# A change to a kernel

A Trainium2 kernel in Tile. Each change is traced through the code before it is run; then its result is given, and at the end why.

## The inputs

The reference program's inputs, by name, type and shape:

~~~text
x: float32 [8, 256, 512]
fside_S2_0: float32 [256]
ctx_2048: float32 [8, 256, 512]
mask_BxSx4224_bf0: bool [8, 256, 1056]
L0_attn_Wq: float32 [512, 512]
L0_attn_Wk: float32 [128, 512]
L0_attn_Wv: float32 [128, 512]
L0_attn_Wo: float32 [512, 512]
L0_attn_lambda_q1: float32 [16]
L0_attn_lambda_k1: float32 [16]
L0_attn_lambda_q2: float32 [16]
L0_attn_lambda_k2: float32 [16]
L0_attn_ln_w: float32 [32]
L0_xattn_k: float32 [32, 512]
L0_ffn_gate_up_proj: float32 [8, 704, 512]
L0_ffn_down_proj: float32 [8, 512, 352]
L0_ffn_router_w: float32 [8, 512]
L1_attn_w_qkv: float32 [1536, 512]
L1_attn_w_o: float32 [512, 512]
L1_xattn_wq: float32 [512, 512]
L1_xattn_wk: float32 [512, 512]
L1_xattn_wv: float32 [512, 512]
L1_xattn_wo: float32 [512, 512]
L1_ffn_W_gate: float32 [16, 512]
L1_ffn_W_qkv: float32 [1536, 512]
~~~

## The kernel

This version passes the check below. Parts that the changes do not touch are left out, as marked.

~~~python
# ... lines 1 to 4 stand in the diff
from concourse import mybir
from concourse._compat import with_exitstack
from concourse.masks import make_identity
F32 = mybir.dt.float32
BF16 = mybir.dt.bfloat16
AF = mybir.ActivationFunctionType
ALU = mybir.AluOpType
AX = mybir.AxisListType
PSUM = bass.MemoryType.PSUM
P = 128
B, S, D = 8, 256, 512
NT = B * S // P
TPG = 4
NG = NT // TPG
GT = TPG * P
KB = D // P
EPS = 1e-5
FAR = 1.0e30
H0, HD0 = 16, 16
LAMBDA_INIT = 0.8 - 0.6 * math.exp(-0.3 * 12)
H1, HD1 = 16, 32
NHEAD = 8
NH = S // NHEAD
E, FF = 8, 352
FCH = [(0, 128), (128, 128), (256, 96)]
KPAD = 128 + D
NB = 2 * B * S // P + E - 1
NS = 2 * B * S // P + E // 2
# ... lines 33 to 38 stand in the diff
    xin = a["x"].rearrange("b s d -> (b s) d").rearrange("(t p) d -> p t d", p=P)
    cin = a["ctx_2048"].rearrange("b s d -> (b s) d").rearrange("(t p) d -> p t d", p=P)
    xout = out.rearrange("b s d -> (b s) d").rearrange("(t p) d -> p t d", p=P)
    const = ctx.enter_context(tc.tile_pool(name="const", bufs=1))
    small = ctx.enter_context(tc.tile_pool(name="small", bufs=4))
    def x_tiles(pool):
        return [pool.tile([P, D], F32, tag=f"x{t}", name=f"x{t}") for t in range(NT)]
    rt = ctx.enter_context(tc.tile_pool(name="m_rt", bufs=1))
    x = []
    x_first = ExitStack()
    x.extend(x_tiles(x_first.enter_context(tc.tile_pool(name="xa", bufs=1))))
# ... lines 50 to 53 left out
    ident = const.tile([P, P], F32, tag="ident", name="ident")
    make_identity(nc, ident)
    ident_b = const.tile([P, P], BF16, tag="ident_b", name="ident_b")
    nc.vector.tensor_copy(ident_b, ident)
    pick = const.tile([P, 32], F32, tag="pick", name="pick")
    nc.vector.tensor_reduce(pick, ident.rearrange("p (s j) -> p j s", s=4), AX.X, ALU.add)
    ones_v = const.tile([P, 32], F32, tag="ones_v", name="ones_v")
    nc.gpsimd.memset(ones_v, 1.0)
    neg_half = const.tile([P, H1], F32, tag="neg_half", name="neg_half")
    nc.gpsimd.memset(neg_half, -0.5)
    dram = ctx.enter_context(tc.tile_pool(name="dram", bufs=1, space=bass.MemoryType.DRAM))
    filters = dram.tile([NH, P, KPAD], F32, tag="filters", name="filters")
    xd = dram.tile([NT, P, D], F32, tag="xd", name="xd")
# ... lines 67 to 72 stand in the diff
            nc.sync.dma_start(
                out=filters[h : h + n],
                in_=a["L0_xattn_k"][h : h + n].unsqueeze(1).broadcast_to([n, P, KPAD]),
            )
    def toeplitz(h):
        flat = filters[h].rearrange("m c -> (m c)")[KPAD - D :]
        return flat.rearrange("(m c) -> m c", c=KPAD - 1)[:, :D]
    flip = [0]
    def evacuate(dst, src):
# ... lines 82 to 86 left out
    def wait_for(ins, name, reason):
        tc.add_manual_dep(
# ... lines 89 to 91 left out
            reason=reason,
        )
    def load_w(slot, at, src, cols, behind=None):
        view = slot[:, at : at + KB * cols].rearrange("p (k c) -> p k c", k=KB)
        ins = nc.sync.dma_start(out=view, in_=src.rearrange("(k p) c -> p k c", p=P))
        if behind:
            wait_for(ins.ins, behind, "not among the tokens' transfers")
# ... lines 99 to 103 left out
    def moments(mv, src):
        st = small.tile([P, 6], F32, tag="bn_st", name="bn_st")
        nc.vector.bn_stats(out=st, in_=src)
        nc.vector.bn_aggr(out=mv, in_=st)
    def norm_later(dst, src, later=lambda f: f()):
# ... lines 109 to 117 left out
    def transpose(psum, dst, src, tag="tr"):
        pt = psum.tile([P, KB, P], F32, tag=tag, name="pt")
        for k in range(KB):
            nc.tensor.transpose(pt[:, k, :], src[:, k * P : (k + 1) * P], ident)
        evacuate(dst, pt)
    def project(ps, lhsT, rhs, n=KB):
        for k in range(n):
            nc.tensor.matmul(ps, lhsT=lhsT(k), rhs=rhs(k), start=(k == 0), stop=(k == n - 1))
    MM, TR = 0.86, 0.45
    def product_steps(tile, lhsT, rhs, done):
        ps = []
        def step(k):
            if k == 0:
                ps.append(tile())
            nc.tensor.matmul(
                ps[0], lhsT=lhsT(k), rhs=rhs(k), start=(k == 0), stop=(k == KB - 1)
            )
            if k == KB - 1:
                done(ps[0])
        return [(MM, lambda k=k: step(k)) for k in range(KB)]
    def turned(pools, dst, src, tag="mm"):
        pt = pools.tile([P, KB, P], F32, tag=tag, name="pt")
# ... lines 140 to 150 stand in the diff
        r = work.tile([P, D], F32, tag="row", name="res", bufs=3)
        nc.vector.tensor_tensor(r, ps, x[t], ALU.add)
        at(1, "mid", norm_later(x[t], r, lambda f: at(0, "end", f)))
    class Pipeline:
        def __init__(self):
            self.steps = []
        def push(self, *stages):
            self.steps.append(list(stages))
            for step in reversed(self.steps):
                step.pop(0)()
            self.steps = [step for step in self.steps if step]
# ... lines 162 to 166 left out
    def diff_attention():
# ... lines 168 to 170 left out
        wk = load_w(w, 2048, a["L0_attn_Wk"], P)
        wq_in = load_w(w, 0, a["L0_attn_Wq"], D)
        wv = load_w(w, 2560, a["L0_attn_Wv"], P)
        wo = w[:, 3072:5120].rearrange("p (k c) -> p k c", k=KB)
# ... lines 175 to 190 left out
        wq = w[:, 5120:7168].rearrange("p (k c) -> p k c", k=KB)
# ... lines 192 to 199 left out
        half = const.tile([P, 2], F32, tag="half", name="half")
# ... lines 201 to 223 left out
            qT = work.tile([P, KB, GT], F32, tag="qT", name="qT")
# ... lines 225 to 229 left out
                    ps.append(pools.tile([P, TPG, P], F32, tag="mm", name="ps_v"))
# ... lines 231 to 247 left out
                        lambda: pools.tile([P, GT], F32, tag="mm", name="ps_k"),
# ... lines 249 to 293 left out
                ps = pools.tile([P, 2, 4], F32, tag="mm", name="ps_ss")
# ... lines 295 to 303 left out
                at(0, "end", lambda: nc.gpsimd.tensor_tensor(rr, rr, neg_half[:, :8], ALU.pow))
# ... lines 305 to 307 left out
                pt = pools.tile([P, 2, P], F32, tag="mm", name="pt_rr")
# ... lines 309 to 322 left out
        last = []
# ... lines 324 to 336 left out
                ps = pools.tile([P, H0], F32, tag="mm", name="ps_ss")
# ... lines 338 to 344 left out
                    wide[i] = work.tile([P, H0, 32], F32, tag="wide", name="wide")
# ... lines 346 to 354 left out
                pt = pools.tile([P, KB, P], F32, tag="mm", name="pt_rr")
# ... lines 356 to 363 left out
                at(1, "fill", out_tile(work, pools, t0 + i, yT, at))
# ... lines 365 to 370 left out
    def long_conv(router, load_experts, xh, ch, ps_t, meanwhile):
        skip = a["fside_S2_0"]
        with ExitStack() as st:
            work = st.enter_context(
                tc.tile_pool(name="c_work", bufs=2, side="right", reuse_waits="tile")
            )
            psum = st.enter_context(tc.tile_pool(name="c_ps", bufs=6, space=PSUM))
# ... lines 378 to 383 left out
            def turn(t):
                transpose(ps_t, xh[t % 2][:, :, t // 2, :], x[t])
# ... lines 386 to 397 left out
                kv = work.tile([P, KB, B, NHEAD, NHEAD], F32, tag="kv", name="kv")
# ... lines 399 to 448 left out
    def first_max(pool, p, n, iota, val, onehot):
        m = p.shape[1]
        shape = [P, m, n]
        nc.vector.tensor_reduce(val, p, AX.X, ALU.max)
        c = pool.tile(shape, F32, tag="fm", name="fm")
        nc.vector.tensor_tensor(c, p, val.unsqueeze(2).broadcast_to(shape), ALU.is_equal)
        nc.vector.tensor_tensor(c, c, iota.unsqueeze(1).broadcast_to(shape), ALU.mult)
        at = pool.tile([P, m], F32, tag="fm_at", name="fm_at")
        nc.vector.tensor_reduce(at, c, AX.X, ALU.min)
        nc.vector.tensor_tensor(
            onehot,
            iota.unsqueeze(1).broadcast_to(shape),
            at.unsqueeze(2).broadcast_to(shape),
            ALU.is_equal,
        )
    def softmax_small(pool, p, n):
        m = p.shape[1]
        shape = [P, m, n]
        mx = pool.tile([P, m], F32, tag="sm_mx", name="sm_mx")
        nc.vector.tensor_reduce(mx, p, AX.X, ALU.max)
        nc.vector.tensor_tensor(p, p, mx.unsqueeze(2).broadcast_to(shape), ALU.subtract)
        nc.scalar.activation(p, p, AF.Exp)
        nc.vector.tensor_reduce(mx, p, AX.X, ALU.add)
        nc.vector.reciprocal(mx, mx)
        nc.vector.tensor_tensor(p, p, mx.unsqueeze(2).broadcast_to(shape), ALU.mult)
    def index_row(pool, n, name):
        r = pool.tile([P, n], F32, tag=name, name=name)
        nc.gpsimd.iota(
            r,
            pattern=[[1, n]],
            base=-n,
            channel_multiplier=0,
            allow_small_or_imprecise_dtypes=True,
        )
        return r
    def experts(rt):
        wide = ExitStack()
# ... lines 486 to 506 left out
        idx = index_row(rt, E, "idx_e")
        before = rt.tile([P, P], F32, tag="before", name="before")
        ones = rt.tile([P, P], F32, tag="ones_m", name="ones_m")
        base = rt.tile([P, E], F32, tag="base", name="base")
        taken = rt.tile([P, PH, E], F32, tag="taken", name="taken")
        v12 = rt.tile([P, 2, NT], F32, tag="v12", name="v12")
        slots = rt.tile([P, 2, NT], mybir.dt.int32, tag="slots", name="slots")
# ... lines 514 to 591 left out
                def choose():
                    norm(PH - 1)
                    lg = rt.tile(shape, F32, tag="lg", name="lg", bufs=2)
                    nc.vector.tensor_tensor(
                        lg,
                        mv[:, :, 0:1].broadcast_to(shape),
                        csum.unsqueeze(1).broadcast_to(shape),
                        ALU.mult,
                    )
                    nc.vector.tensor_tensor(lg, raw, lg, ALU.subtract)
                    nc.vector.tensor_tensor(
                        lg, lg, rstd.unsqueeze(2).broadcast_to(shape), ALU.mult
                    )
                    softmax_small(rt, lg, E)
                    first_max(rt, lg, E, idx, v1, o1)
                    nc.vector.scalar_tensor_tensor(lg, o1, -2.0, lg, ALU.mult, ALU.add)
                    first_max(rt, lg, E, idx, v2, o2)
                    nc.vector.tensor_tensor(o, o1, o2, ALU.add)
                    for i in range(1, PH):
                        nc.vector.tensor_tensor(
                            taken[:, i, :], taken[:, i - 1, :], o[:, i - 1, :], ALU.add
                        )
                def send():
                    ps = ps_t.tile(shape, F32, tag="tr", name="ps_pl")
                    nc.tensor.matmul(ps, lhsT=before, rhs=o, start=True, stop=False)
                    nc.tensor.matmul(ps, lhsT=ones, rhs=taken, start=False, stop=True)
                    place = rt.tile(shape, F32, tag="place", name="place", bufs=2)
                    nc.vector.tensor_tensor(
                        place, ps, base.unsqueeze(1).broadcast_to(shape), ALU.add
                    )
                    for j, oj in enumerate((o1, o2)):
                        nc.vector.tensor_tensor(oj, oj, place, ALU.mult)
                        sj = rt.tile([P, PH], F32, tag="sj", name="sj", bufs=2)
                        nc.vector.tensor_reduce(sj, oj, AX.X, ALU.add)
                        nc.vector.tensor_copy(slots[:, j, half:NT:2], sj)
                    why = "every token has its own slots"
                    for i, t in enumerate(tiles):
                        for j in range(2):
                            ins = nc.gpsimd.indirect_dma_start(
                                out=xs[:, :],
                                out_offset=bass.IndirectOffsetOnAxis(
                                    ap=slots[:, j, t : t + 1], axis=0
                                ),
                                in_=xn[i],
                                in_offset=None,
                            )
                            for group in ("dispatch0", "dispatch1"):
                                tc.declare_no_dep(ins.ins, group=group, reason=why)
                            tc.add_to_no_dep_group(f"dispatch{half}", ins.ins)
                            if half == 0:
                                sent.append(ins.ins.name)
# ... lines 643 to 700 left out
            ex = rt.tile([P, NB], F32, tag="ex", name="ex")[:, :count]
# ... lines 702 to 705 left out
            row = rt.tile([P, NB], F32, tag="row", name="row_b")[:, :count]
# ... lines 707 to 737 left out
        def blocks(ps_t, buffers, late_tokens, meanwhile):
            with ExitStack() as st:
                late = st.enter_context(tc.tile_pool(name="m_dn", bufs=1, side="right", reuse_waits="tile"))
                work = st.enter_context(tc.tile_pool(name="m_work", bufs=2, side="right", reuse_waits="tile"))
                psum = st.enter_context(tc.tile_pool(name="m_ps", bufs=2, space=PSUM))
                xb, behind = {}, []
                why = "made on the chip by a minimum with the last one"
                def load(b):
                    half = int(b >= NE)
                    n = b - half * NE
                    e = nc.values_load(
                        tables["ex", half][0:1, n : n + 1],
                        engines=(mybir.EngineType.PE,),
                        min_val=0,
                        max_val=E - 1,
                        skip_runtime_bounds_check_because=why,
                    )
                    row = nc.values_load(
                        tables["row", half][0:1, n : n + 1],
                        engines=(mybir.EngineType.SP,),
                        min_val=0,
                        max_val=E * ROWS - P,
                        skip_runtime_bounds_check_because=why,
                    )
                    to = buffers[b % len(buffers)]
                    ins = nc.sync.dma_start(out=to, in_=xs[bass.ds(row, P), :])
                    if half == 0:
                        tc.declare_no_dep(
                            ins.ins,
                            group="dispatch1",
                            reason="all slots of these blocks are of tokens of the first half",
                        )
                        for name in sent:
                            wait_for(ins.ins, name, "the tokens of the first half")
                    xb[b] = e, row, to
# ... lines 773 to 783 left out
                def turn(b):
                    xT[b] = work.tile([P, KB, P], F32, tag="xT", name="xT_b")
                    if b < NE:
                        turned(ps_t, xT[b], xb[b][2], "tr")
                    else:
                        transpose(ps_t, xT[b], xb[b][2])
# ... lines 790 to 873 left out
                count = nc.values_load(
                    tables["count"][0:1, 0:1],
                    min_val=0,
                    max_val=NB - NE,
                    skip_runtime_bounds_check_because="a count of blocks",
# ... lines 879 to 890 left out
        def combine(t, buffers):
# ... lines 892 to 894 left out
            def load():
                nc.sync.dma_start(out=x[t], in_=xd[t])
                for j in range(2):
                    nc.gpsimd.indirect_dma_start(
                        out=y[j],
                        out_offset=None,
                        in_=ys[:, :],
                        in_offset=bass.IndirectOffsetOnAxis(ap=slots[:, j, t : t + 1], axis=0),
                    )
            def add(later=lambda f: f()):
                for j in range(2):
                    nc.vector.scalar_tensor_tensor(
                        x[t], y[j], v12[:, j, t : t + 1], x[t], ALU.mult, ALU.add
# ... lines 908 to 914 stand in the diff
            mybir.EngineType.DVE,
            mybir.EngineType.Activation,
            mybir.EngineType.Pool,
        }
        with ExitStack() as st:
            work = st.enter_context(tc.tile_pool(name=f"{name}_work", bufs=2))
            ps_sc = st.enter_context(tc.tile_pool(name=f"{name}_sc", bufs=1, space=PSUM))
            ps_pv = st.enter_context(tc.tile_pool(name=f"{name}_pv", bufs=1, space=PSUM))
            pools = st.enter_context(tc.tile_pool(name=f"{name}_ps", bufs=3, space=PSUM))
            st.enter_context(tc.manual_schedule(engines=engines))
            neg, terms = [], []
            for i in range(2):
                neg.append(work.tile([P, 3, 4, upb], F32, tag=f"neg{i}", name="neg", bufs=1))
# ... lines 928 to 938 left out
            def maxima(u):
                g, b, c = unit(u)
                q, k, _ = groups[g]
                ps = ps_sc.tile([P, 4, D], F32, tag="sc", name="ps_q")
                block = ps[:, :, : 3 * P].rearrange("p s (j k) -> p s j k", j=3)
                for j, (i, keys) in enumerate(((0, 0), (1, 1), (1, 0))):
                    for s in range(4):
                        rows = slice(32 * s, 32 * s + 32)
# ... lines 947 to 953 left out
                d = work.tile([P, 3, 4, P], F32, tag="rows", name="rows", bufs=1 if name == "s" else 2)
# ... lines 955 to 979 left out
            def turn(n):
                ps = pools.tile([P, 2, P], F32, tag="mm", name="ps_n")
                for i in range(2):
                    for s in range(4):
                        nc.tensor.matmul(
                            ps[32 * s : 32 * s + 32, i, :],
                            lhsT=terms[n % 2][:, i, s, :],
                            rhs=ident_b,
                            start=True,
                            stop=True,
                        )
                negT[n] = work.tile([P, S], BF16, tag="negT", name="negT")
                nc.scalar.copy(negT[n], ps.rearrange("p i c -> p (i c)"))
# ... lines 993 to 995 left out
                ps = ps_sc.tile([P, 4, D], F32, tag="sc", name="ps_k")
# ... lines 997 to 1030 left out
            def products(u):
# ... lines 1032 to 1034 left out
                late = u >= units - upb
# ... lines 1036 to 1048 left out
                first = p[:, 0:3:2] if late else p[:, 0:4:3]
# ... lines 1050 to 1062 left out
                if gather:
                    gather(work, pools, at, yT[u // upb], u // upb, c, ps[:, 0, :], r)
                else:
                    nc.vector.tensor_tensor(yT[u // upb][:, c, :], ps[:, 0, :], r, ALU.mult)
            upg = 2 * upb
            units = upg * NG
            wait = upb + 1
            lag = wait + 1
            now = [0]
            events = {}
# ... lines 1073 to 1079 stand in the diff
                    events.setdefault((now[0] + slots, place), []).append(f)
            def happen(place):
                for f in events.pop((now[0], place), []):
                    f()
            def fill(budget):
                while budget > 0.3:
                    if not current:
                        if after and after[0][0] <= now[0]:
                            due[0] = units + 99
                            current.extend(after.pop(0)[1])
# ... lines 1090 to 1102 left out
            def need(slot):
# ... lines 1104 to 1169 left out
    def feature_block(pools, r, xT, w, at, c, scale=1.0):
        cs = slice(at + c * P, at + (c + 1) * P)
        return product_steps(
            lambda: pools.tile([P, GT], F32, tag="mm", name="ps_f"),
            lambda k: w[:, k, cs],
            lambda k: xT[0][:, k, :],
            lambda ps: nc.scalar.mul(r[:, c, :], ps, scale),
        )
    def token_block(pools, xT, w, at, ti, done):
        return product_steps(
            lambda: pools.tile([P, D], F32, tag="mm", name="ps_t"),
            lambda k: xT[0][:, k, ti * P : (ti + 1) * P],
            lambda k: w[:, k, at : at + D],
            done,
        )
    def out_block(pools, yT, i, w, done):
        return product_steps(
            lambda: pools.tile([P, D], F32, tag="mm", name="ps_o"),
# ... lines 1188 to 1195 left out
    def self_attention(wqkv, wo, arrive):
        for steps in zip(*[arrive(t) for t in range(TPG)]):
            for f in steps:
                f()
        def prepare(work, pools, g, at, here):
            qT = work.tile([P, KB, GT], F32, tag="qT", name="qT")
# ... lines 1202 to 1207 left out
            if g + 1 < NG:
                for ti in range(TPG):
                    load, add, norm = arrive((g + 1) * TPG + ti)
                    first = max(0, 2 * KB * g - 1 + ti)
# ... lines 1212 to 1214 left out
            for ti in range(TPG):
                need.append(
                    (
                        5 + ti // 2 * (4 if g == NG - 1 else 2),
                        token_block(
                            pools, xT, wqkv, 2 * D, ti,
                            lambda ps, ti=ti: nc.scalar.copy(v[:, ti, :], ps),
# ... lines 1222 to 1241 left out
    def quadrants(m):
        return [[m[:, 2 * j : 2 * j + 2, i * S : (i + 1) * S] for j in range(2)] for i in range(2)]
    def seven_weights(work, w, eng):
        (a11, a12), (a21, a22) = quadrants(w)
        sums = [work.tile([P, 2, S], F32, tag="ws", name="ws", bufs=9) for _ in range(3)]
        eng.tensor_tensor(sums[0], a21, a22, ALU.add)
        eng.tensor_tensor(sums[1], sums[0], a11, ALU.subtract)
        eng.tensor_tensor(sums[2], a12, sums[1], ALU.subtract)
        eng.tensor_tensor(a21, a11, a21, ALU.subtract)
# ... lines 1251 to 1262 stand in the diff
            rows, cols = (tokens, weights) if token_major else (weights, tokens)
            for i in range(2):
                project(
                    ps[:, i, :],
                    lambda k: rows[n][:, k, i * P : (i + 1) * P],
                    lambda k: cols[n][:, k, :],
                    n=2,
                )
# ... lines 1271 to 1288 stand in the diff
            sc, sm = [], []
            def scores():
                for i in range(2):
                    ps = ps_s.tile([P, 2 * S], F32, tag="sc", name="ps_x")
                    q = lambda k: qT[:, k, q0 + i * P : q0 + (i + 1) * P]
                    project(ps[:, :S], q, lambda k: ctxT[:, k, :])
                    project(ps[:, S:], q, lambda k: kT[:, k, q0 : q0 + S])
                    mx = small.tile([P, 1], F32, tag="xmx", name="xmx")
                    nc.vector.tensor_reduce(mx, ps, AX.X, ALU.max, negate=True)
                    nc.vector.tensor_scalar(mx, mx, scale, None, ALU.mult)
                    sc.append(work.tile([P, 2 * S], F32, tag="sc", name="sc_x"))
                    sm.append(small.tile([P, 1], F32, tag="xsm", name="xsm"))
                    nc.scalar.activation(sc[i], ps, AF.Exp, bias=mx, scale=scale, accum_out=sm[i])
                    nc.vector.reciprocal(sm[i], sm[i])
            def products():
# ... lines 1304 to 1306 left out
                yT.append(work.tile([P, KB, S], F32, tag="yT", name="yT_x", bufs=1))
                for f in range(0, KB, 2):
                    po = pools.tile([P, 2, S], F32, tag="pv", name="po_x", bufs=2)
                    for i in range(2):
                        cols = slice((f + i) * P, (f + i + 1) * P)
                        project(
# ... lines 1313 to 1315 left out
                        )
                    nc.scalar.copy(yT[0][:, f : f + 2, :], po)
            def out():
                for i in range(2):
                    ps = pools.tile([P, D], F32, tag="mm", name="ps_o")
                    project(
# ... lines 1322 to 1328 stand in the diff
            return scores, products, out
        with ExitStack() as st:
            work = st.enter_context(tc.tile_pool(name="x_work", bufs=2))
            pools = st.enter_context(tc.tile_pool(name="x_ps", bufs=4, space=PSUM))
            ps_s = st.enter_context(tc.tile_pool(name="x_pss", bufs=2, space=PSUM))
            wq7 = seven_weights(work, wq, nc.vector)
            wk7 = seven_weights(work, wk, nc.gpsimd)
            wv7 = seven_weights(work, wv, nc.gpsimd)
            pipe = Pipeline()
            for g in range(NG):
                ctxs = []
                for n in range(2 * g, 2 * g + 2):
                    cx = work.tile([P, 2, D], F32, tag="cx", name="cx_x")
                    nc.sync.dma_start(out=cx, in_=cin[:, 2 * n : 2 * n + 2, :])
                    ctxT = work.tile([P, KB, S], F32, tag="ctxT", name="ctxT_x")
                    nc.sync.dma_start(out=ctxT, in_=ctx_d[:, :, n * S : (n + 1) * S])
                    ctxs.append((cx, ctxT))
                xT = work.tile([P, KB, GT], F32, tag="xT", name="xT", bufs=1)
                for ti in range(TPG):
                    transpose(pools, xT[:, :, ti * P : (ti + 1) * P], x[g * TPG + ti], "mm")
                x7 = seven_tokens(work, xT)
                qT = work.tile([P, KB, GT], F32, tag="qT", name="qT", bufs=1)
# ... lines 1351 to 1359 stand in the diff
                for n, (cx, ctxT) in zip(range(2 * g, 2 * g + 2), ctxs):
                    pipe.push(*batch(work, pools, ps_s, n, qT, kT, v, cx, ctxT))
            pipe.flush()
    def routed_weights(w):
# ... lines 1364 to 1442 stand in the diff
                ps = pools.tile([P, KB, P], F32, tag="mm", name="ps_y")
                for k in range(KB):
                    nc.tensor.transpose(ps[:, k, :], yT[:, k, i * P : (i + 1) * P], ident)
                add_norm_later(work, t, ps.rearrange("p k d -> p (k d)"), at)
                at(1, "mid", lambda: nc.sync.dma_start(out=xout[:, t, :], in_=x[t]))
            for i in range(2):
# ... lines 1449 to 1455 stand in the diff
        pool = st_self.enter_context(
            tc.tile_pool(name="w_self", bufs=1, side="right", reuse_waits="tile")
        )
        w = pool.tile([P, 2 * half], F32, tag="w", name="w_l1a")
        with ExitStack() as st_blocks:
            pool = st_blocks.enter_context(
                tc.tile_pool(name="c_half", bufs=1, side="right", reuse_waits="tile")
            )
            first = pool.tile([P, 2 * half], F32, tag="first", name="first_h")
            ps_t = st_blocks.enter_context(tc.tile_pool(name="c_pst", bufs=2, space=PSUM))
# ... lines 1466 to 1486 left out
        x[:] = x_tiles(ctx.enter_context(tc.tile_pool(name="xb", bufs=1)))
        st_cross = ExitStack()
        pool = st_cross.enter_context(tc.tile_pool(name="w_cross", bufs=1))
        w_x = pool.tile([P, 8192], F32, tag="w", name="w_l1x")
        w_cross = []
        def arrive(t):
            load, add, norm = combine(t, w_x)
            def last():
                norm()
                if t == NT - 1:
# ... lines 1497 to 1507 stand in the diff
    "ctx_2048",
    "L0_attn_lambda_q1",
    "L0_attn_lambda_k1",
    "L0_attn_lambda_q2",
    "L0_attn_lambda_k2",
    "L0_attn_ln_w",
# ... lines 1514 to 1551 left out
~~~

## The check

Each version is built for the chip and then run in the instruction-level simulator with its race detector on. The run must end, and the outputs must be finite and agree with the reference within bounds. A version can fail by a data race, a semaphore race, a deadlock, NaN or inf, wrong values, a read of memory that it has not written, or a refusal by the build. The simulator fills memory that was never written with NaN and refuses most reads of bytes that still belong to an earlier tile. Tile gives a tile its slot at its first write; tiles of one tag take their slots in the order in which the code first writes them, while other ready work may be reordered; a deadlock over slots is found when the kernel is built.

## Change 1, to the kernel above

~~~diff
--- before.py
+++ after.py
@@ -1,4 +1,5 @@
 import math
+from bisect import insort
 from contextlib import ExitStack
 import concourse.bass as bass
 import concourse.tile as tile
@@ -33,6 +34,7 @@
 ROWS = B * S + P
 PH = NT // 2
 NE = (PH * 2 * P - E * (P - 1) - 1) // P + 1
+NKB = PH + H1 - 1
 @with_exitstack
 def decoder_kernel(ctx: ExitStack, tc: tile.TileContext, a: dict, out: bass.AP):
     nc = tc.nc
@@ -67,6 +69,7 @@
     xs = dram.tile([E * ROWS, D], F32, tag="xs", name="xs")
     ys = dram.tile([E * ROWS, D], F32, tag="ys", name="ys")
     ctx_d = dram.tile([P, KB, B * S], F32, tag="ctx_d", name="ctx_d")
+    kv_d = [dram.tile([NKB * P, 2 * HD1], F32, tag=f"kv{i}", name=f"kv{i}") for i in range(2)]
     def spread_filters():
         n = NH // 4
         for h in range(0, NH, n):
@@ -140,11 +143,11 @@
         for k in range(KB):
             nc.tensor.transpose(pt[:, k, :], src[:, k * P : (k + 1) * P], ident)
         nc.scalar.copy(dst, pt)
-    def turned_group(work, pools, g):
+    def turned_group(work, pools, g, tag="xT"):
         xT = []
         def step(ti):
             if ti == 0:
-                xT.append(work.tile([P, KB, GT], F32, tag="xT", name="xT", bufs=1))
+                xT.append(work.tile([P, KB, GT], F32, tag=tag, name="xT", bufs=1))
             turned(pools, xT[0][:, :, ti * P : (ti + 1) * P], x[g * TPG + ti])
         return xT, [(0, [(TR, lambda ti=ti: step(ti))]) for ti in range(TPG)]
     def add_norm_later(work, t, ps, at):
@@ -908,7 +911,7 @@
                     )
                 norm.append(norm_later(x[t], x[t], later))
             return load, add, lambda: norm[0]()
-        return clear_slots, load_experts, load_gu_last, router, blocks, combine, wide
+        return clear_slots, load_experts, load_gu_last, router, blocks, combine, wide, (before, ones)
     def causal_attention(name, prepare, finish, upb=KB, gather=None):
         engines = {
             mybir.EngineType.PE,
@@ -1073,7 +1076,9 @@
             queue, after, current = [], [], []
             due = [0]
             def at(slots, place, f):
-                if place == "fill":
+                if place == "due":
+                    at(slots, "start", lambda: insort(queue, f, key=lambda piece: piece[0]))
+                elif place == "fill":
                     after.append((now[0] + slots, f))
                     after.sort(key=lambda piece: piece[0])
                 else:
@@ -1251,12 +1256,12 @@
         return a11, a12, sums[1], a21, a22, sums[0], sums[2]
     def seven_tokens(work, xT):
         (b11, b21), (b12, b22) = quadrants(xT)
-        t = work.tile([P, 4, 2, S], F32, tag="ts", name="ts", bufs=1)
+        t = work.tile([P, 3, 2, S], F32, tag="ts", name="ts", bufs=1)
         nc.vector.tensor_tensor(t[:, 0], b12, b11, ALU.subtract)
-        nc.gpsimd.tensor_tensor(t[:, 2], b22, b12, ALU.subtract)
         nc.vector.tensor_tensor(t[:, 1], b22, t[:, 0], ALU.subtract)
-        nc.vector.tensor_tensor(t[:, 3], b21, t[:, 1], ALU.subtract)
-        return b11, b21, t[:, 1], t[:, 2], t[:, 3], t[:, 0], b22
+        nc.gpsimd.tensor_tensor(b12, b22, b12, ALU.subtract)
+        nc.vector.tensor_tensor(t[:, 2], b21, t[:, 1], ALU.subtract)
+        return b11, b21, t[:, 1], b12, t[:, 2], t[:, 0], b22
     def seven_products(work, pools, weights, tokens, dst, token_major=False):
         def product(n):
             ps = pools.tile([P, 2, S], F32, tag="mm", name="ps_7")
@@ -1271,18 +1276,19 @@
             return ps
         def part(name):
             return work.tile([P, 2, S], F32, tag=name, name=name, bufs=1)
-        p1, u2, u3 = part("p1"), part("u2"), part("u3")
+        p1, u2 = part("p1"), part("u2")
         add = lambda out, ps, other: nc.vector.tensor_tensor(out, ps, other, ALU.add)
         nc.scalar.copy(p1, product(0))
         add(dst(0, 0), product(1), p1)
         add(u2, product(2), p1)
+        u3 = part("p1")
         add(u3, product(3), u2)
         add(dst(1, 0), product(4), u3)
         ps = product(5)
         add(dst(1, 1), ps, u3)
         add(u2, ps, u2)
         add(dst(0, 1), product(6), u2)
-    def cross_attention(wq, wk, wv, wo):
+    def cross_attention(wq, wk, wv, wo, half):
         scale = D**-0.5
         def batch(work, pools, ps_s, n, qT, kT, v, cx, ctxT):
             q0 = n % 2 * S
@@ -1322,7 +1328,7 @@
                         ps, lambda k: yT[0][:, k, i * P : (i + 1) * P], lambda k: wo[:, k, :]
                     )
                     t = 2 * n + i
-                    r = work.tile([P, D], F32, tag="row", name="res")
+                    r = work.tile([P, D], F32, tag="row", name="res", bufs=3)
                     nc.vector.scalar_tensor_tensor(r, ps, sm[i], x[t], ALU.mult, ALU.add)
                     layernorm(x[t], r)
             yT = []
@@ -1351,9 +1357,27 @@
                 q = quadrants(qT)
                 seven_products(work, pools, wq7, x7, lambda i, l: q[l][i])
                 pipe.flush()
+                if g == NG - 1:
+                    steps = half.blocks(work, pools, evacuate)
+                    for f in steps[: NKB // 2]:
+                        f()
                 kT = work.tile([P, KB, GT], F32, tag="kT", name="kT", bufs=1)
                 k = quadrants(kT)
                 seven_products(work, pools, wk7, x7, lambda i, l: k[l][i])
+                if 0 < g < NG - 1:
+                    for ti in range(TPG):
+                        xt = work.tile([P, KB, P], F32, tag="xT_b", name="xT_g")
+                        transpose(pools, xt, x[(g - 1) * TPG + ti], "mm")
+                        half.gate(pools, (g - 1) * TPG + ti, lambda k: xt[:, k, :])
+                if g == NG - 2:
+                    half.choose()
+                    half.places(pools)
+                    half.send(range(PH))
+                if g == NG - 1:
+                    for f in steps[NKB // 2 :]:
+                        f()
+                    for t in range(PH):
+                        half.gather(t)
                 v = work.tile([P, TPG, D], F32, tag="v", name="v_x", bufs=1)
                 vq = quadrants(v)
                 seven_products(work, pools, wv7, x7, lambda i, l: vq[i][l], True)
@@ -1364,79 +1388,207 @@
         return load_w(w, 0, a["L1_ffn_W_qkv"], 3 * D), load_w(
             w, 3 * D * KB, a["L1_ffn_W_gate"], H1
         )
-    def routed_attention(wqkv, wg):
-        idx = index_row(const, H1, "idx_h")
+    class Heads:
+        def __init__(self, pool, counting, wqkv, wg, first, kv):
+            self.pool, self.first, self.kv, self.wg = pool, first, kv, wg
+            self.before, self.ones = counting
+            self.w = wqkv[:, :, D:].rearrange("p k (a h d) -> p k h a d", a=2, d=HD1)
+            self.logits = pool.tile([P, PH, H1], F32, tag="logits", name="logits")
+            self.top = pool.tile([P, PH], F32, tag=f"top{first}", name="top")
+            self.slots = pool.tile([P, PH], mybir.dt.int32, tag=f"slots{first}", name="slots_h")
+            self.heads = pool.tile([P, NKB], mybir.dt.int32, tag=f"heads{first}", name="i_head")
+            self.rows = kv_d[first // PH]
+        def tile(self, shape, name):
+            return self.pool.tile([P, *shape], F32, tag=name, name=name)
+        def gate(self, pools, t, xT):
+            ps = pools.tile([P, H1], F32, tag="mm", name="ps_g")
+            project(ps, xT, lambda k: self.wg[:, k, :])
+            nc.vector.tensor_copy(self.logits[:, t - self.first, :], ps)
+        def choose(self):
+            self.ind = self.tile([PH, H1], "ind")
+            softmax_small(self.pool, self.logits, H1)
+            first_max(self.pool, self.logits, H1, idx_h, self.top, self.ind)
+            self.taken = self.tile([PH, H1], "taken_h")
+            nc.vector.memset(self.taken[:, 0, :], 0.0)
+            for i in range(1, PH):
+                nc.vector.tensor_tensor(
+                    self.taken[:, i, :], self.taken[:, i - 1, :], self.ind[:, i - 1, :], ALU.add
+                )
+            self.all = self.tile([H1], "all_h")
+            nc.vector.tensor_tensor(
+                self.all, self.taken[:, PH - 1, :], self.ind[:, PH - 1, :], ALU.add
+            )
+        def places(self, pools):
+            ps = pools.tile([P, PH + 1, H1], F32, tag="mm", name="ps_pl")
+            nc.tensor.matmul(ps[:, PH, :], lhsT=self.ones, rhs=self.all, start=True, stop=True)
+            nc.tensor.matmul(ps[:, :PH, :], lhsT=self.before, rhs=self.ind, start=True, stop=False)
+            nc.tensor.matmul(ps[:, :PH, :], lhsT=self.ones, rhs=self.taken, start=False, stop=True)
+            shape = [P, H1, PH]
+            c = self.tile([NKB, H1], "c_h").rearrange("p b h -> p (b h)")[:, : H1 * PH].rearrange("p (m n) -> p m n", n=PH)
+            n = self.tile([H1], "n_h")
+            nc.vector.tensor_copy(n, ps[:, PH, :])
+            nc.vector.tensor_tensor(
+                c,
+                n.unsqueeze(2).broadcast_to(shape),
+                full_h.unsqueeze(1).broadcast_to(shape),
+                ALU.is_gt,
+            )
+            nb = self.tile([H1], "nb_h")
+            nc.vector.tensor_reduce(nb, c, AX.X, ALU.add)
+            shape = [P, H1, H1]
+            c = self.tile([NKB, H1], "c_h").rearrange("p b h -> p (b h)")[:, : H1 * H1].rearrange("p (m n) -> p m n", n=H1)
+            nc.vector.tensor_tensor(c, nb.unsqueeze(1).broadcast_to(shape), upto, ALU.mult)
+            end = self.tile([H1], "end_h")
+            nc.vector.tensor_reduce(end, c, AX.X, ALU.add)
+            base = self.tile([H1], "base_h")
+            nc.vector.tensor_tensor(base, end, nb, ALU.subtract)
+            nc.vector.tensor_scalar(base, base, float(P), None, ALU.mult)
+            place = self.tile([PH, H1], "place_h")
+            nc.vector.tensor_tensor(
+                place, ps[:, :PH, :], base.unsqueeze(1).broadcast_to([P, PH, H1]), ALU.add
+            )
+            nc.vector.tensor_tensor(place, place, self.ind, ALU.mult)
+            slot = self.tile([PH], "slot_h")
+            nc.vector.tensor_reduce(slot, place, AX.X, ALU.add)
+            nc.vector.tensor_copy(self.slots, slot)
+            shape = [P, NKB, H1]
+            c = self.tile([NKB, H1], "c_h").rearrange("p b h -> p (b h)")[:, : NKB * H1].rearrange("p (m n) -> p m n", n=H1)
+            nc.vector.tensor_tensor(
+                c,
+                end.unsqueeze(1).broadcast_to(shape),
+                blk_h.unsqueeze(2).broadcast_to(shape),
+                ALU.is_le,
+            )
+            ex = self.tile([NKB], "ex_h")
+            nc.vector.tensor_reduce(ex, c, AX.X, ALU.add)
+            nc.vector.tensor_scalar(ex, ex, float(H1 - 1), None, ALU.min)
+            nc.vector.tensor_copy(self.heads, ex)
+        def send(self, tiles):
+            for i in tiles:
+                ins = nc.gpsimd.indirect_dma_start(
+                    out=xs[:, :],
+                    out_offset=bass.IndirectOffsetOnAxis(ap=self.slots[:, i : i + 1], axis=0),
+                    in_=x[self.first + i],
+                    in_offset=None,
+                )
+                if self.first == 0:
+                    tc.declare_no_dep(ins.ins, group="heads", reason="every token has its own slot")
+                    tc.add_to_no_dep_group("heads", ins.ins)
+        def blocks(self, work, pools, copy):
+            xb, xT, out = {}, {}, []
+            def load(b):
+                if b < NKB:
+                    xb[b] = work.tile([P, D], F32, tag="row", name="xb_h", bufs=3)
+                    nc.sync.dma_start(out=xb[b], in_=xs[b * P : (b + 1) * P, :])
+            def turn(b):
+                if b < NKB:
+                    pt = pools.tile([P, KB, P], F32, tag="mm", name="pt_h")
+                    for k in range(KB):
+                        nc.tensor.transpose(pt[:, k, :], xb[b][:, k * P : (k + 1) * P], ident)
+                    xT[b] = work.tile([P, KB, P], F32, tag="xT_b", name="xT_h")
+                    copy(xT[b], pt)
+                    del xb[b]
+                    load(b + 3)
+            def step(b):
+                if b == 0:
+                    for i in range(3):
+                        load(i)
+                    turn(0)
+                turn(b + 1)
+                e = nc.values_load(
+                    self.heads[0:1, b : b + 1],
+                    engines=(mybir.EngineType.PE,),
+                    min_val=0,
+                    max_val=H1 - 1,
+                    skip_runtime_bounds_check_because="made on the chip by a minimum with the last one",
+                )
+                if b % 8 == 0:
+                    out.append(pools.tile([P, 8, 2, HD1], F32, tag="mm", name="ps_kv"))
+                xT_b = xT.pop(b)
+                for k in range(KB):
+                    nc.tensor.matmul(
+                        out[-1][:, b % 8],
+                        lhsT=xT_b[:, k, :],
+                        rhs=self.w[:, k, bass.ds(e, 1)],
+                        start=(k == 0),
+                        stop=(k == KB - 1),
+                    )
+                n = b % 8 + 1
+                if n == 8 or b == NKB - 1:
+                    y = work.tile([P, 8, 2 * HD1], F32, tag="sc", name="kv_b")
+                    copy(y[:, :n], out.pop()[:, :n].rearrange("p b a d -> p b (a d)"))
+                    rows = self.rows[(b + 1 - n) * P : (b + 1) * P, :]
+                    nc.sync.dma_start(out=rows.rearrange("(b p) c -> p b c", p=P), in_=y[:, :n])
+            return [lambda b=b: step(b) for b in range(NKB)]
+        def gather(self, t):
+            i = t - self.first
+            nc.gpsimd.indirect_dma_start(
+                out=self.kv[:, t, :],
+                out_offset=None,
+                in_=self.rows[:, :],
+                in_offset=bass.IndirectOffsetOnAxis(ap=self.slots[:, i : i + 1], axis=0),
+            )
+    def routed_attention(wqkv, wg, halves, kv):
         def prepare(work, pools, g, at, here):
             qT = work.tile([P, KB, GT], F32, tag="qT", name="qT")
             kT = work.tile([P, GT], F32, tag="kT1", name="kT1")
             v = work.tile([P, TPG, HD1], F32, tag="v1", name="v1_r")
-            k4 = work.tile([P, TPG, 4, HD1], F32, tag="k4", name="k4")
-            ind = work.tile([P, TPG, H1], F32, tag="ind", name="ind")
-            itop = work.tile([P, TPG, H1], F32, tag="itop", name="itop")
-            def gates():
-                ps = pools.tile([P, TPG, H1], F32, tag="mm", name="ps_g")
-                for ti in range(TPG):
-                    project(
-                        ps[:, ti, :],
-                        lambda k: xT[0][:, k, ti * P : (ti + 1) * P],
-                        lambda k: wg[:, k, :],
-                    )
-                gate = work.tile([P, TPG, H1], F32, tag="gate", name="gate")
-                nc.vector.tensor_copy(gate, ps)
-                softmax_small(work, gate, H1)
-                top = work.tile([P, TPG], F32, tag="top", name="top")
-                first_max(work, gate, H1, idx, top, ind)
+            tiles = slice(g * TPG, (g + 1) * TPG)
+            half = halves[g // 2]
+            def keys_turned():
+                rows = kv[:, tiles, :]
+                k4 = work.tile([P, TPG, 4, HD1], F32, tag="k4", name="k4")
+                shape = [P, TPG, 4, HD1]
+                nc.scalar.copy(k4, rows[:, :, :HD1].unsqueeze(2).broadcast_to(shape))
+                top = half.top[:, g % 2 * TPG : (g % 2 + 1) * TPG]
                 nc.vector.tensor_tensor(
-                    itop, ind, top.unsqueeze(2).broadcast_to([P, TPG, H1]), ALU.mult
-                )
-            def chosen(dst, ps, by):
-                sel = work.tile([P, H1, HD1], F32, tag="sel", name="sel")
-                nc.vector.tensor_tensor(
-                    sel,
-                    ps.rearrange("p (h d) -> p h d", d=HD1),
-                    by.unsqueeze(2).broadcast_to([P, H1, HD1]),
-                    ALU.mult,
-                )
-                nc.vector.tensor_reduce(dst, sel.rearrange("p h d -> p d h"), AX.X, ALU.add)
-            def key(ti, ps):
-                k = k4[:, ti]
-                chosen(k[:, 0, :], ps, ind[:, ti, :])
-                nc.vector.tensor_copy(k[:, 1:4, :], k[:, 0:1, :].broadcast_to([P, 3, HD1]))
-            def keys_turned():
+                    v, rows[:, :, HD1:], top.unsqueeze(2).broadcast_to([P, TPG, HD1]), ALU.mult
+                )
                 pt = pools.tile([P, TPG, P], F32, tag="mm", name="pt_k")
                 for ti in range(TPG):
                     nc.tensor.transpose(
                         pt[:, ti, :], k4[:, ti].rearrange("p r d -> p (r d)"), ident
                     )
                 nc.scalar.copy(kT, pt.rearrange("p t q -> p (t q)"))
-            xT, need = turned_group(work, pools, g)
-            need.append((0, [(0.8, gates)]))
+            if g < 2:
+                xT, need = turned_group(work, pools, g)
+            else:
+                xT, need = late[g], []
             need.append((0, feature_block(pools, qT, xT, wqkv, 0, 0, HD1**-0.5)))
-            for ti in range(TPG):
-                need.append(
-                    (0, token_block(pools, xT, wqkv, D, ti, lambda ps, ti=ti: key(ti, ps)))
-                )
-            for c in range(1, 3):
-                need.append((0, feature_block(pools, qT, xT, wqkv, 0, c, HD1**-0.5)))
-            need.append((0, [(TR, keys_turned)]))
-            for c in range(3, KB):
+            keys = [(TR, keys_turned)]
+            if g < 2:
+                need.append((0, keys))
+            else:
+                at(2 * KB * g - 1 - here, "due", (2 * KB * g, keys))
+            for c in range(1, KB):
                 need.append((c, feature_block(pools, qT, xT, wqkv, 0, c, HD1**-0.5)))
-            for ti in range(TPG):
-                need.append(
-                    (
-                        5 + ti // 2 * (4 if g == NG - 1 else 2),
-                        token_block(
-                            pools, xT, wqkv, 2 * D, ti,
-                            lambda ps, ti=ti: chosen(v[:, ti, :], ps, itop[:, ti, :]),
-                        ),
-                    )
-                )
+            if g == 0:
+                half = halves[1]
+                for n in range(2, NG):
+                    late[n], turns = turned_group(work, pools, n, f"xT{n}")
+                    for ti, (_, steps) in enumerate(turns):
+                        t = n * TPG + ti
+                        tokens = lambda k, n=n, ti=ti: late[n][0][:, k, ti * P : (ti + 1) * P]
+                        gate = lambda t=t, tokens=tokens: half.gate(pools, t, tokens)
+                        need.append((n + ti // 2, steps + [(0.2, gate)]))
+                at(4, "mid", half.choose)
+                at(5, "fill", [(0.4, lambda: half.places(pools))])
+                for i in range(PH):
+                    at(6 + i // 2, ("mid", "end")[i % 2], lambda i=i: half.send([i]))
+                steps = half.blocks(work, pools, nc.scalar.copy)
+                for i in range(4):
+                    piece = [(1.0, f) for f in steps[NKB * i // 4 : NKB * (i + 1) // 4]]
+                    at(10, "due", (11 + i, piece))
+                for i in range(PH):
+                    at(14 + i // TPG, "end", lambda i=i: half.gather(PH + i))
+            need.sort(key=lambda piece: piece[0])
             return (
                 need,
                 lambda rows, c, at, n: qT[rows, c, at : at + n],
                 lambda rows, c, at, n: kT[rows, at : at + n],
                 lambda k, h: v[:, k, :],
             )
+        late = {}
         def finish(work, pools, t0, yT, at):
             def out(i):
                 t = t0 + i
@@ -1449,7 +1601,7 @@
                 at(1, "fill", [(TR, lambda i=i: out(i))])
             return 2 * TR
         causal_attention("r", prepare, finish)
-    clear_slots, load_experts, load_gu_last, router, blocks, combine, wide = experts(rt)
+    clear_slots, load_experts, load_gu_last, router, blocks, combine, wide, counting = experts(rt)
     diff_attention()
     with ExitStack() as st_self:
         half = B * P * KB
@@ -1497,11 +1649,37 @@
                     w_cross.extend(cross_weights(w_x))
             return load, add, last
         self_attention(*w_self, arrive)
-    with tc.tile_pool(name="w_routed", bufs=1, side="right") as pool:
+    with ExitStack() as st:
+        pool = st.enter_context(tc.tile_pool(name="w_routed", bufs=1, side="right"))
         w_routed = routed_weights(pool.tile([P, 6400], F32, tag="w", name="w_l1f"))
-        cross_attention(*w_cross)
+        pool = st.enter_context(tc.tile_pool(name="h_rt", bufs=1, side="right"))
+        idx_h = index_row(pool, H1, "idx_h")
+        full_h = pool.tile([P, PH], F32, tag="full_h", name="full_h")
+        blk_h = pool.tile([P, NKB], F32, tag="blk_h", name="blk_h")
+        for row, step in ((full_h, P), (blk_h, 1)):
+            nc.gpsimd.iota(
+                row,
+                pattern=[[step, row.shape[-1]]],
+                base=0,
+                channel_multiplier=0,
+                allow_small_or_imprecise_dtypes=True,
+            )
+        upto = pool.tile([P, H1, H1], F32, tag="upto", name="upto")
+        nc.gpsimd.memset(upto, 1.0)
+        nc.gpsimd.affine_select(
+            out=upto,
+            in_=upto,
+            compare_op=ALU.is_ge,
+            fill=0.0,
+            base=0,
+            pattern=[[1, H1], [-1, H1]],
+            channel_multiplier=0,
+        )
+        kv = pool.tile([P, NT, 2 * HD1], F32, tag="kv", name="kv_t")
+        halves = [Heads(pool, counting, *w_routed, i * PH, kv) for i in range(2)]
+        cross_attention(*w_cross, halves[0])
         st_cross.close()
-        routed_attention(*w_routed)
+        routed_attention(*w_routed, halves, kv)
 _AS_IS = [
     "x",
     "fside_S2_0",
~~~

### Trace

1. Diff, in order.
   - `insort` import.
   - `NKB`.
   - DRAM `kv_d`, two tensors of 2944 x 64.
   - `turned_group` gets a tag.
   - `experts` also returns `(before, ones)`.
   - `at` gets a "due" place.
   - `seven_tokens` writes `b12` in place, and `ts` shrinks to 3.
   - `seven_products` reuses tag "p1" for `u3`.
   - `cross_attention` takes `half`, gives "row" bufs=3, and adds gates, `choose`, `places`, `send`, `blocks` and `gather` for tiles 0-7.
   - Class `Heads` is new.
   - `routed_attention` loses its per-token selection and reads `kv` rows and `half.top`.
   - Setup adds pool `h_rt`, `idx_h`, `full_h`, `blk_h`, `upto`, `kv` and `halves`.

2. Is `NKB` large enough? NT = 8*256/128 = 16, PH = 8, H1 = 16, NKB = 23. The 1024 tokens of a half over 16 heads need at most 8 + 15 = 23 blocks. The count holds. The rows of `xs` used are 0..2943 of 8*2176 = 17408.

3. Padding rows of a block are never sent by `Heads.send`. They hold what `xs` had before, and `clear_slots`, which would settle that, is left out. A padding row reaches only its own output row of the product, since tokens are the columns of `lhsT`, and no gather index names it.

4. Does the in-place `nc.gpsimd.tensor_tensor(b12, b22, b12, ALU.subtract)` lose a needed value? `t[:, 0]` reads the old `b12` before it in the code, and Tile orders that WAR. After `x7` the printed group loop of cross attention does not read `xT` again. The returned seven are the same quantities as before. For `u3 = part("p1")`, the last read of `p1` is `add(u2, product(2), p1)`, ahead of the first write of `u3`. Both are clean.

5. Cross attention, by group. At g=1, `pipe.flush()` has finished the batches of g=0, so tiles 0..3 are final and are gated. At g=2, tiles 4..7 are gated, then come `choose`, `places` and `send(range(8))`. At g=3, 11 steps run, then the kT products, then the other 12, then gathers 0..7. After step 10, "row" holds xb 12, 13 and 14, and no `r` is requested until the batches after all the steps. `ps_kv` takes one of 4 "mm" banks, and banks sum to 4 + 2 + 2 = 8. No slot cycle shows.

6. `places` arithmetic. `n > 0,128,...,896` summed gives ceil(n/128). `upto[m,n]` is 1 for m >= n, so `end` is inclusive and `base = (end - nb)*128`. The block head is the number of `end[h] <= b`, capped at 15. The three `c_h` views take 128, 256 and 368 of 368 elements. PSUM: the `PH` column's group ends before the next `start=True`, and the Trainium skill (PSUM page) says such a start clears bits over the bank, not data, so the counts survive. Each DVE operation has at most one PSUM input. Correct.

7. `ps_kv` is [P, 8, 2, 32], 2048 bytes, one bank. Block b's four matmuls finish before block b+1 starts its group, so clearing bits costs no open sum. The stores cover 8 + 8 + 7 = 23 blocks, so every row of `kv_d` is written before a gather reads it. The weight view (a h d) picks 32 key and 32 value columns of head e.

8. `logits` of both halves share one slot. The second half's first write is a gate in routed attention, after the first half's `choose`. `top0` and `top8` have tags of their own: `halves[0].top` is written by `choose` at g=2 of cross attention, `halves[1].top` only by the `choose` of routed attention.

9. Routed attention, prepare(g=0). `half = halves[g // 2]` gives `halves[0]`. `keys_turned` is then defined and contains `top = half.top[:, g % 2 * TPG : (g % 2 + 1) * TPG]`. It is stored, not called: `keys = [(TR, keys_turned)]`, `need.append((0, keys))`. Which object does it see when it runs? A nested Python function reads the enclosing variable at call time. Later in the same call stands `if g == 0:` / `half = halves[1]`. Nothing puts it back before `return`. So for g=0 the closure resolves `half` to `halves[1]`.

10. Who writes `halves[1].top[:, 0:4]` before that read? Its only writer is `first_max(..., self.top, self.ind)` in `choose`, put off by `at(4, "mid", half.choose)`. The gates feeding it have due slots 2 to 4. The keys of g=0 have due slot 0, since the first scores need kT, and `need.sort` is stable with 0 ahead of 2. The DVE is among the engines of `manual_schedule`, so its instructions are kept in code order. The multiplication making `v` thus reads `top8` ahead of its only write, when that tile has no slot or data.

11. Could the read be benign for another reason? `rows` for g=0 are `kv[:, 0:4]`, gathered in cross attention, so that operand is fine. The scalar factor alone is wrong. For g=1, `half` is `halves[0]` and not rebound, columns 4:8, correct. For g=2 and 3, `halves[1]` is meant and `choose` ran long before.

12. Remaining places in routed attention. The second-half sends run in slots 6..9, blocks enter at slot 10 with dues 11..14, and gathers follow in 14 (tiles 8..11) and 15 (tiles 12..15). The keys of g=2 enter at 15 and those of g=3 at 23, after their gathers. Could "row" deadlock between the block pieces and the residual tiles, as three waiting xb tiles fill it? By the printed lag, 6, the first outs come about slot 10 and the next about 14, either side of the pieces, but the lines of `fill`, `need` and the finish call are left out, so this stays only possible. The space sum cannot be formed either.

13. Weighing. The rebound `half` is certain on every schedule: the value scaling of the first group takes the second half's probabilities before they exist. The first symptom expected is the read of a tile never written. A builder complaint or a NaN would be other faces of it, and the slot question of step 12 ranks below. The forecast is a failure by an unwritten read.

Verdict before the run: it reads memory that it has not written, or goes out of bounds (chance of passing: 4 in 100).

### Result

The version read memory that it had not written, or went out of bounds.

~~~text
RuntimeError: Attempt to read data for sbuf tensor top_11841 (id: 1313) accessed memory that's potentially conflicting with
  - w_l1a_5072 (line 1611, id: 453)
~~~

## Trying a fix

Steps 9 and 10 found it: `top_11841` is likely the tile tagged `top8`, read by `keys_turned` before `choose` writes it, over bytes last held by `w_l1a_5072` (its line 1611, id 453). A repair must give the closure a half that `half = halves[1]` cannot rebind.

~~~diff
--- before.py
+++ after.py
@@ -1535,5 +1535,4 @@
             v = work.tile([P, TPG, HD1], F32, tag="v1", name="v1_r")
             tiles = slice(g * TPG, (g + 1) * TPG)
-            half = halves[g // 2]
             def keys_turned():
                 rows = kv[:, tiles, :]
@@ -1541,5 +1540,5 @@
                 shape = [P, TPG, 4, HD1]
                 nc.scalar.copy(k4, rows[:, :, :HD1].unsqueeze(2).broadcast_to(shape))
-                top = half.top[:, g % 2 * TPG : (g % 2 + 1) * TPG]
+                top = halves[g // 2].top[:, g % 2 * TPG : (g % 2 + 1) * TPG]
                 nc.vector.tensor_tensor(
                     v, rows[:, :, HD1:], top.unsqueeze(2).broadcast_to([P, TPG, HD1]), ALU.mult
~~~

`keys_turned` now indexes `halves` by its own `g`, which nothing rebinds, so groups 0 and 1 read the `top` written in cross attention and groups 2 and 3 the later one. `half` is left only for the deferred work of group 0. No tile, bank or byte is added. The remaining risk is a fault hidden behind this one: a value error. That weighs less than the repair. Chance of passing: 84 in 100.

The patched version passed the check.

The pass confirms that indexing `halves` by `g` inside `keys_turned` cures the fault; the patched version was not run on a chip. It adds no order and gives up neither an overlap nor a part of the change. Removing `half = halves[g // 2]` only drops a name left without a reader, and no run tested that hunk alone. The cycle over the "row" slots, a guess at left-out scheduling, did not show.

## Why change 1 failed

The rule that decides the case is Python's: a nested function looks up an enclosing variable when it is called, not when it is defined. It comes from the language and the code. That the tile is the second half's follows from the same code: both tiles are named `top`, but only the second half's is read ahead of its write, and the version that reads the first half's instead passes. The check's text adds that most reads of bytes still belonging to an earlier tile are refused.

Before the change, `keys_turned` read only `k4` and the constant `ident`, and the factor `top` was a local of `gates`, made and used within one call. On a chip (not run) the faulty program would scale group 0's values by stale bytes, so the result would be wrong there too.

The trace in hindsight. The forecast was right. Step 9 decided it, by noting that `keys_turned` is stored, not called, and that `half` is rebound afterwards; step 10 supplied the missing writer by comparing due 0 with dues 2 to 4. Recounted, 23 blocks, 2944 rows, 8 banks, `c_h` views of 128, 256 and 368 elements, and a lag of 6 hold. Step 12's slots for the outs, "about slot 10", were a guess over left-out lines, and step 3 left `clear_slots` open. The patched version keeps the same "row" tiles and block pieces and passes, which settles the doubted deadlock, the unsummed space and the padding rows for the simulator.

To carry over. When a change defers closures to a later slot, look for any enclosing variable they read that may be reassigned before they run, whether further down in the same call or by a later turn of a loop, and check which object, already written or not, each closure gets when it runs.
